# A change to a kernel

A Trainium2 kernel in raw Bass. Each change is traced through the code before it is run; then its result is given, and at the end why.

## The inputs

From the reference program:

~~~python
kernel_name = 'mk_cond_seq_d2_seqx_r4_9d95fd'
~~~

The reference program's inputs, by name, type and shape:

~~~text
x: float32 [8, 512, 256]
cond_1024: float32 [8, 256]
mask_BxS_bf1: bool [8, 512]
mask_BxS_bk0: bool [8, 512]
L0_cond_torus_dist: float32 [1, 512, 512]
L0_cond_ln1_g: float32 [256]
L0_cond_ln1_b: float32 [256]
L0_cond_Wqkv: float32 [256, 768]
L0_cond_Wout: float32 [256, 256]
L0_cond_torus_scale: float32 [16]
L0_cond_ln2_g: float32 [256]
L0_cond_ln2_b: float32 [256]
L0_cond_W1: float32 [256, 1024]
L0_cond_b1: float32 [1024]
L0_cond_W2: float32 [1024, 256]
L0_cond_b2: float32 [256]
L0_cond_Wt: float32 [256, 512]
L0_cond_bt: float32 [512]
L1_cond_qkv_w: float32 [256, 768]
L1_cond_proj_w: float32 [256, 256]
L1_cond_proj_b: float32 [256]
L1_cond_fc1_w: float32 [256, 1024]
L1_cond_fc1_b: float32 [1024]
L1_cond_fc2_w: float32 [1024, 256]
L1_cond_fc2_b: float32 [256]
L1_cond_ada1_w: float32 [256, 256]
L1_cond_ada1_b: float32 [256]
L1_cond_ada2_w: float32 [256, 1536]
L1_cond_ada2_b: float32 [1536]
~~~

## The kernel

This version passes the check below. Parts that the changes do not touch are left out, as marked.

~~~python
from contextlib import ExitStack
import concourse.bass as bass
from concourse import mybir
ALU = mybir.AluOpType
ACT = mybir.ActivationFunctionType
F32 = mybir.dt.float32
F32R = mybir.dt.float32r
U8 = mybir.dt.uint8
I32 = mybir.dt.int32
# ... lines 10 to 16 stand in the diff
    F = d["L0_cond_W1"].shape[1]
    HD = D // H
    TT = L // P
    DC = D // P
    FCH = F // P
    HG = 4
    G = H // HG
    SLOT = P // HG
    KROWS = 4 * HD
    UNITS = 2 * H
    HALF = L // 2
    GQ = 2 * G
    TILES = 2 * UNITS
# ... lines 30 to 43 left out
    STEPS = UNITS + 5
    AT_HEAD = {0: [("v", 0), ("v", 1)], 1: [("t3", 0), ("t3", 1), ("v", 2), ("v", 3)],
               2: [("t1", 0), ("t1", 1), ("wout", 0)], 3: [("wout", 1), ("wout", 2), ("wout", 3)],
               4: [("qk", 0)], 5: [("qk", 1)], 6: [("qk", 2)], 7: [("qk", 3), ("t2", 0), ("t2", 1)],
               8: [("up", 0), ("up", 1)], 9: [("up", 2), ("up", 3)], 10: [("up", 4), ("up", 5)],
               11: [("up", 6), ("up", 7)], 13: [("down", 0)], 14: [("down", 1)], 16: [("down", 2)], 18: [("down", 3)]}
# ... lines 50 to 55 stand in the diff
    TURN = 2
    ATTEND = [(0, 1, 6), (1, 3, 7), (3, 4, 8)]
    OUT = 8
# ... lines 59 to 69 left out
    for order in ORDER:
        passed = [(p, 0) for p in order if kind(p) == 1]
        for turn in range(B):
            passed += [(p, turn + kind(p)) for p in order if 0 <= turn + kind(p) < B]
# ... lines 74 to 79 left out
    for blk in range(2):
        for p in ORDER[blk]:
            for turn in range(1, B - 1):
                b = turn + kind(p)
# ... lines 84 to 87 left out
    with ExitStack() as ctx:
        def sb(name, shape, dt=F32):
            return ctx.enter_context(nc.sbuf_tensor(name, shape, dt))
# ... lines 91 to 94 left out
        x_mid = dram("x_mid", (B, L, D))
        qk_halves = dram("qk_halves", (2, B, 2, 2, D, L))
        mod_rows = dram("mod_rows", (B, 4 * D))
        flags = nc.dram_tensor("flags", (1, 1), I32, kind="Internal").ap()
        score = ctx.enter_context(nc.psum_tensor("score", [P, 2, L], F32))
        score_bank = [score[:, i, :] for i in range(2)]
# ... lines 101 to 105 left out
        w_qkv = sb("w_qkv", [P, 2, DC, 3 * D], F32R)
        w_out = sb("w_out", [P, 2, DC, D], F32R)
        w_up = sb("w_up", [P, 2, DC, F], F32R)
        w_down = sb("w_down", [P, FCH, D])
        up_bias = sb("up_bias", [P, FCH])
        down_bias = sb("down_bias", [P, D])
# ... lines 112 to 118 stand in the diff
        ab = sb("ab", [P, 2, DC, B])
        x_in_t = sb("x_in_t", [P, TT, D])
        x_res = sb("x_res", [P, TT, D])
        x_norm = sb("x_norm", [P, TT, D])
        branch = dist[:, 0:2, :].rearrange("p a (c n) -> p (a c) n", n=D)
        mod = dist[:, 2:4, :].rearrange("p a (c n) -> p (a c) n", n=D)
        feat_a = sb("feat_a", [P, 2, DC, L], F32R)
        feat_m = sb("feat_m", [P, 2, DC, L], F32R)
        qk_high = sb("qk_high", [P, 4, L], F32R)
        qk_low = sb("qk_low", [P, 4, L], F32R)
        q_rows = sb("q_rows", [KROWS + 1, 2, HG, L], F32R)
        k_rows = sb("k_rows", [KROWS + 1, 2, HG, L], F32R)
        v_ext = sb("v_ext", [P, TT, H, SLOT])
        bias = sb("bias", [P, 2, 2, L])
        shifted = sb("shifted", [P, 3, 2, L])
        probs = sb("probs", [P, RING, TT, HALF])
        head_out = sb("head_out", [P, 2, HALF])
        inv_sum = sb("inv_sum", [P, TT, HG])
        attn = sb("attn", [P, TT, D])
        hidden = sb("hidden", [P, FCH, L])
        feat_tmp = hidden[:, FCH - DC:FCH, :]
        row_max = sb("row_max", [P, 2 * TT])
# ... lines 141 to 144 left out
        mask_row = sb("mask_row", [KROWS + 1, L], U8)
        mask_neg = sb("mask_neg", [KROWS + 1, L], F32R)
# ... lines 147 to 162 left out
        early = shifted[0:B, 0:2, :, :].rearrange("p a b c -> p (a b c)")
        ada2_bias = early[:, 0:1536]
        ada = bias[0:B, :, :, :].rearrange("p a b c -> p (a b c)")[:, 0:1536]
        all_masks = probs[0:1, RING - 1, :, :].rearrange("p a b -> p (a b)").bitcast(U8)[:, 0:B * L]\
            .rearrange("p (b l) -> p b l", b=B)
        mod_out = x_res[0:B, :, :].rearrange("p a b -> p (a b)")
# ... lines 169 to 189 left out
        S = []
        for blk in range(2):
            n = {"blk": blk}
# ... lines 193 to 199 stand in the diff
                         "mean_ready0", "mean_ready1", "var_ready0", "var_ready1", "rstd_ready0", "rstd_ready1",
                         "norm_ready0", "norm_ready1", "mid_ready", "res_ready0", "res_ready1", "scaled",
                         "y_ready", "y_stored"):
                n[name] = sem(f"b{blk}_{name}")
            S.append(n)
        def after(eng, s, b, per_batch, n):
            eng.wait_ge(s, b * per_batch + n)
        def after_alone(eng, s, b, per_batch, n):
            eng.wait_ge(s, b * per_batch + n)
            if not isinstance(b, int):
                eng.sem_inc(carried, 1)
# ... lines 211 to 229 left out
        def run(eng, blk, prologue, turn, epilogue, masked=True):
            prologue()
            if blk == 0 or not masked:
                straight(turn, False)
            else:
                flag = eng.value_load(flags[0:1, 0:1], min_val=0, max_val=1)
                with eng.If(flag > 0):
                    for b in range(2):
                        turn(b, b > 0, True, False, False)
                    with eng.Fori(2, B - 2) as b:
                        turn(b, True, True, True, False)
                    for b in range(B - 2, B):
                        turn(b, True, b + 1 < B, True, False)
                with eng.Else():
                    straight(turn, True)
            epilogue()
        def straight(turn, short):
            for b in range(B):
                turn(b, b > 0, b + 1 < B, b > 1, short)
        def pieces(blk, k, b, has_back, has_front, table=None):
            for p in (table or AT_STEP[blk]).get(k, []):
                if {-1: has_back, 0: True, 1: has_front}[kind(p)]:
# ... lines 252 to 255 left out
        def _(sp):
            def load_small(dst, src):
                sp.dma_start(dst, src).then_inc(small_loaded, 16)
# ... lines 259 to 261 left out
            def load_weights(blk, pre, up_b, down, down_b):
                for dst, src in ((w_down[:, :, :], d[pre + down].rearrange("(c p) n -> p c n", p=P)),
                                 (up_bias[:, :], d[pre + up_b].rearrange("(c p) -> p c", p=P)),
                                 (down_bias[:, :], d[pre + down_b].unsqueeze(0).broadcast_to([P, D])),
                                 (out_bias[:, :], d["L1_cond_proj_b"].unsqueeze(0).broadcast_to([P, D]))):
                    sp.dma_start(dst, src).then_inc(w_loaded[blk], 16)
            with nc.allow_non_contiguous_dma(reason="small vectors laid on partitions"):
                load_small(cond_t[:, 0, :], d["cond_1024"][:, 0:P].rearrange("b p -> p b"))
                load_small(cond_t[:, 1, :], d["cond_1024"][:, P:D].rearrange("b p -> p b"))
                load_small(w_t, d["L0_cond_Wt"].rearrange("(c p) n -> p c n", p=P))
                load_small(bt_col[:, :], d["L0_cond_bt"].rearrange("(c p) -> p c", p=P))
                load_small(ln1_gb[:, 0, :], d["L0_cond_ln1_g"].rearrange("(c p) -> p c", p=P))
                load_small(ln1_gb[:, 1, :], d["L0_cond_ln1_b"].rearrange("(c p) -> p c", p=P))
                load_small(ln2_gb[:, 0, :], d["L0_cond_ln2_g"].rearrange("(c p) -> p c", p=P))
                load_small(ln2_gb[:, 1, :], d["L0_cond_ln2_b"].rearrange("(c p) -> p c", p=P))
                load_small(ada1, d["L1_cond_ada1_w"].rearrange("(c p) n -> p c n", p=P))
                load_small(ada1_col[:, :], d["L1_cond_ada1_b"].rearrange("(c p) -> p c", p=P))
# ... lines 279 to 285 stand in the diff
                sp.wait_ge(dve_consts, DVE_CONSTS)
                sp.wait_ge(pool_consts, POOL_CONSTS)
                sp.wait_ge(setup_step, SETUP_STEPS)
# ... lines 289 to 292 left out
                for blk, s in enumerate(S):
                    x_src = (d["x"], x_mid)[blk]
                    y_dst = (x_mid, out)[blk]
                    mask = (d["mask_BxS_bf1"], d["mask_BxS_bk0"])[blk]
# ... lines 297 to 299 left out
                    def load_res(b, s=s, x_src=x_src):
                        sp.dma_start(x_res[:, :, :], x_src[b].rearrange("(t p) n -> p t n", p=P))\
                            .then_inc(s["res_loaded"], 16)
                    def load_mod(b, s=s):
                        sp.dma_start(mod.rearrange("p a n -> p (a n)"),
                                     mod_rows[b].unsqueeze(0).broadcast_to([P, 4 * D])).then_inc(s["mod_loaded"], 16)
                    def load_mask(b, s=s, mask=mask, blk=blk):
                        sp.dma_start(mask_row[KROWS:KROWS + 1, :], mask[bass.ds(b, 1), :])\
                            .then_inc(s["mask_loaded"], 16)
                        if blk == 1:
                            sp.dma_start(mask_col[:, :], mask[b].rearrange("(t p) -> p t", p=P))\
                                .then_inc(s["col_loaded"], 16)
                    def store_halves(b, s=s, blk=blk):
                        for c in range(4):
# ... lines 314 to 317 left out
                            sp.dma_start(qk_halves[blk, b, 0, c % 2, rows, :], qk_high[:, c, :].bitcast(F32))\
# ... lines 319 to 321 left out
                    def load_group(b, g, s=s, blk=blk):
                        after_alone(sp, (s["halves_stored0"], s["halves_stored1"])[g // 2], b, 64, 64)
                        if g == 2:
                            sp.sem_inc(s["base_free"], 1)
                        after_alone(sp, s["mask_ready"], b, 1, 1)
                        if not isinstance(b, int) or G * b + g >= 2:
                            after_alone(sp, s["scores_ready"], b, TILES, TILES // G * (g - 1))
                        loaded = (s["group0_loaded"], s["group1_loaded"])[g % 2]
                        rows = slice(HG * HD * g, HG * HD * (g + 1))
# ... lines 331 to 337 left out
                        sp.dma_start(k_rows[KROWS:KROWS + 1, g % 2, :, :].bitcast(F32),
                                     mask_neg[KROWS:KROWS + 1, :].bitcast(F32).unsqueeze(1)
                                     .broadcast_to([1, HG, L])).then_inc(loaded, 16)
                    def store_y(b, s=s, y_dst=y_dst):
                        after_alone(sp, s["y_ready"], b, 1, 2)
                        sp.dma_start(y_dst[b].rearrange("(t p) n -> p t n", p=P), x_norm[:, :, :])\
                            .then_inc(s["y_stored"], 16)
                    def prologue(s=s, blk=blk):
                        load_x(0)
                        load_mask(0)
                        if blk == 1:
                            after_alone(sp, s["dense_ready"], 0, 0, place(1, ("t1", DC - 1), 0) + 1)
# ... lines 350 to 353 left out
                    def next_mask(b, s=s, blk=blk):
                        after_alone(sp, s["group1_loaded"], b, 2 * 9 * 16, 2 * 9 * 16)
                        after_alone(sp, s["group0_loaded"], b, 2 * 9 * 16, 2 * 9 * 16)
                        if blk == 1:
                            after_alone(sp, s["vmask_ready"], b, 1, 1)
                        load_mask(b + 1)
                    def turn0(b, has_back, has_front, s=s):
                        if has_back:
                            after_alone(sp, s["y_ready"], b, 1, 0)
                            load_res(b - 1)
                        if has_front:
                            after_alone(sp, s["norm_ready0"], b, 1, 1)
# ... lines 366 to 368 left out
                        if has_front:
# ... lines 370 to 372 left out
                        if has_back:
                            store_y(b - 1)
                        if has_front:
                            load_group(b + 1, 1)
                    def turn1(b, has_back, has_front, has_older, s=s):
                        if has_older:
                            store_y(b - 2)
                        if has_back:
                            after_alone(sp, s["y_ready"], b, 1, 0)
# ... lines 382 to 388 left out
                        if has_front:
                            store_halves(b + 1)
                        load_group(b, 3)
                        if has_front:
# ... lines 393 to 395 left out
                    def turn(b, has_back, has_front, has_older, short, blk=blk):
                        if blk == 0:
                            turn0(b, has_back, has_front)
                        else:
                            turn1(b, has_back, has_front, has_older)
                    def epilogue(s=s, blk=blk):
# ... lines 402 to 407 left out
                        if blk == 0:
                            sp.wait_ge(s["probs_used"], GQ * B + 1)
# ... lines 410 to 414 left out
                    run(sp, blk, prologue, turn, epilogue, False)
        @block.gpsimd
        def _(pool):
# ... lines 418 to 423 left out
            for blk, s in enumerate(S):
                def inverse_std(b, n, s=s):
                    after_alone(pool, s[f"mean_ready{n}"], b, 1, 1)
                    pool.tensor_scalar_add(var_eps[:, n, :], mean_var[:, n, :, 1], EPS).then_inc(s[f"var_ready{n}"], 1)
                    after(pool, s[f"var_ready{n}"], b, 1, 1)
# ... lines 429 to 437 stand in the diff
                    after_alone(pool, s["probs_used"], b, GQ, 1)
                    after_alone(pool, s["col_loaded"], b, 16, 16)
                    pool.tensor_copy(mask_colf[:, :], mask_col[:, :]).then_inc(s["col_ready"], 1)
# ... lines 441 to 452 stand in the diff
                        after(pool, s["mod_loaded"], b, 16, 16)
                    else:
                        piece_ready(pool, s, ("t2", DC - 1), b)
                    pool.tensor_tensor(x_res[:, :, :], x_res[:, :, :],
                                       mod[:, 2 * n + 1:2 * n + 2, :].broadcast_to([P, TT, D]), ALU.add)\
                        .then_inc(s[f"res_ready{n}"], 1)
                    after_alone(pool, s[f"res_ready{n}"], b, 1, 1)
# ... lines 460 to 466 stand in the diff
                        add_shift(b, 1)
                    if has_front:
                        mask(b + 2)
                        if blk == 1:
                            value_mask(b + 2)
                    if blk == 1:
                        inverse_std(b, 1)
                def prologue(blk=blk):
                    mask(0)
                    if blk == 0:
# ... lines 477 to 485 stand in the diff
                        mask(b + 1)
                        if blk == 1:
                            value_mask(b + 1)
                run(pool, blk, prologue, turn, lambda: back(B - 1, False), False)
        @block.tensor
        def _(pe):
# ... lines 492 to 504 left out
            for c in range(3):
                bank = (score_bank[0], score_bank[1], turned_bank[0])[c]
# ... lines 507 to 516 left out
            for blk, s in enumerate(S):
# ... lines 518 to 524 left out
                def down_chunks(b, first, last, s=s, blk=blk):
                    for n in range(first, last):
# ... lines 527 to 533 left out
                        mm = pe.matmul(dense_bank[bank_of(blk, piece)][:, 0:D], hidden[:, c, P * i:P * i + P],
# ... lines 535 to 537 left out
                def dense(piece, b, s=s, blk=blk):
# ... lines 539 to 562 left out
                    elif name == "qk":
                        col = D * (i % 2) + P * (i // 2)
                        mm = products(bank[:, :], [(halves(w_qkv, c, slice(col, col + P)), halves(feat_a, c, every))
                                                   for c in range(DC)])
                    elif name == "v":
                        mm = products(bank[:, 0:D], [(halves(feat_a, c, tokens),
                                                      halves(w_qkv, c, slice(2 * D, 3 * D))) for c in range(DC)])
                    elif name == "t3":
                        mm = transposes(bank, attn, i)
                    elif name == "wout":
                        mm = products(bank[:, 0:D], [(halves(feat_m, c, tokens), halves(w_out, c, slice(0, D)))
                                                     for c in range(DC)])
                    elif name == "t2":
                        mm = transposes(bank, x_norm if blk == 0 else x_res, i)
# ... lines 577 to 580 left out
                def scores(b, u, s=s):
                    g, half, j = u // 8, u // 4 % 2, u % 4
# ... lines 583 to 585 left out
                    for i in range(2):
# ... lines 587 to 589 left out
                        pe.matmul(score_bank[t % 2][:, :], q_rows[:, g % 2, j, q0:q0 + P],
                                  k_rows[:, g % 2, j, :], start=True, stop=True).then_inc(s["scores_ready"], 1)
                def turn_unit(b, u, s=s):
                    after(pe, s["shifted_ready"], b, UNITS, u + 1)
                    for pair in range(2):
# ... lines 595 to 601 left out
                        mm.then_inc(s["turned_ready"], 1)
                def attend(b, gq, key_tiles, s=s, blk=blk):
# ... lines 604 to 617 left out
                    if key_tiles[-1] == TT - 1:
                        mm.then_inc(s["probs_used"], 1)
# ... lines 620 to 626 left out
                def head_scores_of(b, h, s=s):
# ... lines 628 to 636 left out
                    mm.then_inc(s["scores_ready"], TT)
                def turn_head(b, h, s=s):
                    after(pe, s["scores_used"], b, TILES, TT * h + TT + 2)
                    after(pe, s["probs_ready"], b, TILES, max(TT * (h - 1) + 2, 2))
                    for t in range(TT):
                        mm = pe.transpose(turned_bank[h % 2][:, P * t:P * t + P],
                                          shifted[:, h % 3, 0, P * t:P * t + P], ident[:, :])
                    mm.then_inc(s["turned_ready"], TT)
                def attend_heads(b, g, s=s):
# ... lines 646 to 648 left out
                    after(pe, s["probs_ready"], b, TILES, TT * HG * (g + 1) + 2)
                    after(pe, s["head_out_ready"], b, GQ, 2 * g + 1)
                    for j in range(HG):
                        mm = pe.matmul(pv_bank[SLOT * j:SLOT * j + SLOT, :], v_ext[:, TT - 1, HG * g + j, :],
                                       head_probs[:, (HG * g + j) % RING, :], start=True, stop=True,
                                       skip_group_check=True)
                    mm.then_inc(s["probs_used"], 2)
# ... lines 656 to 661 left out
                def short_turn(b, has_back, has_front):
                    for k in range(HEAD_STEPS):
                        if k < H:
                            head_scores_of(b, k)
                        if 1 <= k <= H:
                            turn_head(b, k - 1)
                        if k >= 5 and (k - 5) % HG == 0:
                            attend_heads(b, (k - 5) // HG)
                        if k >= 6 and (k - 6) % HG == 0:
                            heads_to_tokens(b, (k - 6) // HG)
                        for piece, of in pieces(1, k, b, has_back, has_front, AT_HEAD):
                            dense(piece, of)
                        if has_back and k in DOWN_HEAD:
                            down_chunks(b - 1, *DOWN_HEAD[k])
                def turn(b, has_back, has_front, has_older, short, blk=blk):
                    if short:
                        short_turn(b, has_back, has_front)
                        return
                    for k in range(STEPS):
                        if k < UNITS:
                            scores(b, k)
                        for first, last, lag in ATTEND:
                            if k >= lag and (k - lag) % 4 == 0 and (k - lag) // 4 < GQ:
                                attend(b, (k - lag) // 4, range(first, last))
                        if TURN <= k < TURN + UNITS:
                            turn_unit(b, k - TURN)
                        if k >= OUT + 2 and (k - OUT - 2) % 4 == 0:
                            to_tokens(b, (k - OUT - 2) // 4)
                        for piece, of in pieces(blk, k, b, has_back, has_front):
                            dense(piece, of)
                        if has_back and k in DOWN_STEP[blk]:
                            down_chunks(b - 1, *DOWN_STEP[blk][k])
                    for gq in range(GQ):
                        if OUT + 2 + 4 * gq >= STEPS:
                            to_tokens(b, gq)
# ... lines 697 to 705 left out
                run(pe, blk, prologue, turn, epilogue)
        @block.scalar
        def _(act):
# ... lines 709 to 715 left out
            for c in range(DC):
                act.activation(u_t[:, c, :], dense_bank[1][:, B * c:B * c + B], ACT.Silu,
                               bias=ada1_col[:, c:c + 1]).then_inc(silu_ready, 1)
# ... lines 719 to 721 left out
            for blk, s in enumerate(S):
                if blk == 1:
                    act.wait_ge(w_loaded[blk], 16 * W_LOADS)
                def dense(piece, b, s=s, blk=blk):
                    name, i = piece
                    bank = dense_bank[bank_of(blk, piece)]
                    if name in ("t1", "t2", "t3"):
                        piece_ready(act, s, piece, b)
                        high = (feat_a if name == "t1" else feat_m)[:, 0, i, :]
                        if blk == 0 and name != "t3":
                            factor, offset = ((ab[:, x, i, bass.ds(b, 1)] if name == "t1" else ln2_gb[:, x, i:i + 1])
                                              for x in range(2))
                            act.activation(feat_tmp[:, i, :], bank[:, :], ACT.Identity, scale=factor, bias=offset)\
# ... lines 735 to 738 left out
                            act.activation(high, bank[:, :], ACT.Copy).then_inc(s[name + "_high"], 1)
                    elif name == "qk":
                        piece_ready(act, s, piece, b)
# ... lines 742 to 748 stand in the diff
                                after(act, s["col_ready"], b, 1, 1)
                            after(act, s["probs_used"], b, GQ, 1)
                        piece_ready(act, s, piece, b)
                        act.activation(v_ext[:, i, :, 0:HD], bank[:, 0:D].rearrange("p (h e) -> p h e", h=H),
                                       ACT.Copy, scale=1.0 if blk == 0 else mask_colf[:, i:i + 1])\
                            .then_inc(used(s, piece), 1)
                    elif name == "up":
                        piece_ready(act, s, piece, b)
                        act.activation(hidden[:, i, :], bank[:, :], ACT.Gelu_apprx_tanh if blk == 0 else ACT.Gelu,
                                       bias=up_bias[:, i:i + 1]).then_inc(used(s, piece), 1)
# ... lines 759 to 767 stand in the diff
                    elif u >= RING and (u - RING) % HG == 0:
                        after(act, s["probs_used"], b, GQ, 1 + (u - RING) // HG + 1)
                    for pair in range(2):
                        z = 2 * u + pair
                        after(act, s["turned_ready"], b, TILES, z + 1)
                        act.activation(probs[:, u % RING, 2 * pair:2 * pair + 2, :],
                                       turned_bank[z % 2][:, :].rearrange("p (a c) -> p a c", a=2), ACT.Exp)\
                            .then_inc(s["probs_ready"], 1)
                def take_out(b, gq, s=s):
                    after(act, s["probs_used"], b, GQ, gq + 1 + 1)
# ... lines 778 to 780 left out
                def head_exp(b, h, s=s):
                    if h == 0:
                        after(act, s["probs_used"], b, GQ, 1)
                    elif h >= RING and (h - RING) % HG == 0:
                        after(act, s["probs_used"], b, GQ, 1 + 2 * ((h - RING) // HG + 1))
                    after(act, s["turned_ready"], b, TILES, TT * h + TT)
                    act.activation(head_probs[:, h % RING, :], turned_bank[h % 2][:, :], ACT.Exp)\
                        .then_inc(s["probs_ready"], TT)
                def take_heads_out(b, g, s=s):
                    after(act, s["probs_used"], b, GQ, 2 * g + 2 + 1)
                    after(act, s["attn_ready"], b, GQ, 2 * g + 2)
                    act.activation(all_out, pv_bank[:, :], ACT.Copy).then_inc(s["head_out_ready"], 2)
                def short_turn(b, has_back, has_front):
                    for k in range(HEAD_STEPS):
                        if 1 <= k <= H:
                            head_exp(b, k - 1)
                        if k >= 5 and (k - 5) % HG == 0:
                            take_heads_out(b, (k - 5) // HG)
                        for piece, of in pieces(1, k, b, has_back, has_front, AT_HEAD):
                            dense(piece, of)
                def turn(b, has_back, has_front, has_older, short, blk=blk):
# ... lines 802 to 819 stand in the diff
                def prologue(blk=blk):
                    for piece in ORDER[blk]:
                        if kind(piece) == 1:
# ... lines 823 to 829 left out
                run(act, blk, prologue, turn, epilogue)
        @block.vector
        def _(dve):
            steps = 0
            def step(ins):
                nonlocal steps
                steps += 1
                ins.then_inc(setup_step, 1)
                dve.wait_ge(setup_step, steps)
# ... lines 839 to 843 left out
            dve.memset(no_bias[:, :], 0.0).then_inc(dve_consts, 1)
            step(dve.memset(v_ext[:, :, :, :], 0.0))
            dve.memset(v_ext[:, :, :, HD], 1.0).then_inc(dve_consts, 1)
            dve.memset(q_rows[KROWS:KROWS + 1, :, :, :].bitcast(F32), 1.0).then_inc(dve_consts, 1)
            for s in S:
                for name, n in (("base_free", 1), ("scores_used", 2), ("bias_used", 2),
                                ("probs_ready", 2), ("probs_used", 1), ("head_out_ready", 1), ("attn_ready", 2),
# ... lines 851 to 857 stand in the diff
            step(dve.tensor_scalar_add(tp[:, 0:2, :], tp[:, 0:2, :], 1.0))
            step(dve.tensor_tensor(ab[:, 0, :, :], tp[:, 0:2, :],
                                   ln1_gb[:, 0, :].unsqueeze(2).broadcast_to([P, DC, B]), ALU.mult))
            step(dve.tensor_tensor(ab[:, 1, :, :], tp[:, 0:2, :],
                                   ln1_gb[:, 1, :].unsqueeze(2).broadcast_to([P, DC, B]), ALU.mult))
            step(dve.tensor_tensor(ab[:, 1, :, :], ab[:, 1, :, :], tp[:, 2:4, :], ALU.add))
            low_weights(0)
            for c in range(3):
                dve.wait_ge(ada_ready, c + 1)
                bank = (score_bank[0], score_bank[1], turned_bank[0])[c]
                step(dve.tensor_tensor(ada[:, L * c:L * c + L], bank[0:B, :], ada2_bias[:, L * c:L * c + L], ALU.add))
            for n in range(2):
                shift, scale, gate = (ada[:, (3 * n + m) * D:(3 * n + m + 1) * D] for m in range(3))
                step(dve.scalar_tensor_tensor(out=mod_out[:, 2 * n * D:(2 * n + 1) * D], in0=scale, scalar=1.0,
                                              in1=gate, op0=ALU.add, op1=ALU.mult))
                step(dve.tensor_tensor(mod_out[:, (2 * n + 1) * D:(2 * n + 2) * D], shift, gate, ALU.mult))
            step(dve.tensor_reduce(early_max[:, :], all_masks[:, :, 0:EARLY], mybir.AxisListType.X, ALU.max))
            step(dve.tensor_reduce(early_any[:, :], early_max[:, :], mybir.AxisListType.X, ALU.max))
            step(dve.tensor_copy(early_flag[:, :], early_any[:, :]))
            assert steps == SETUP_STEPS
            dve.wait_ge(setup_done, 1)
            for blk, s in enumerate(S):
                def norm_stats(b, n, src, s=s):
                    for t in range(TT):
                        ins = dve.bn_stats(stats[:, n, t, :], src[:, t, :])
                    ins.then_inc(s[f"stats_ready{n}"], 1)
                    after_alone(dve, s[f"stats_ready{n}"], b, 1, 1)
                    for t in range(TT):
                        ins = dve.bn_aggr(mean_var[:, n, t, :], stats[:, n, t, :])
                    ins.then_inc(s[f"mean_ready{n}"], 1)
                def norm_apply(b, n, src, s=s):
                    after(dve, s[f"rstd_ready{n}"], b, 1, 1)
                    for t in range(TT):
                        ins = dve.tensor_scalar(x_norm[:, t, :], src[:, t, :], mean_var[:, n, t, 0:1],
                                                rstd[:, n, t:t + 1], ALU.subtract, ALU.mult)
                    ins.then_inc(s[f"norm_ready{n}"], 1)
                def modulate(b, n, out_t, done, s=s):
                    after(dve, s[f"norm_ready{n}"], b, 1, 1)
                    dve.tensor_tensor(x_norm[:, :, :], x_norm[:, :, :],
                                      mod[:, 2 * n:2 * n + 1, :].broadcast_to([P, TT, D]), ALU.mult)\
# ... lines 898 to 900 left out
                    dve.tensor_tensor(out_t, x_norm[:, :, :], x_res[:, :, :], ALU.add).then_inc(s[done], 1)
                def norm(what, n, b, s=s, blk=blk):
# ... lines 903 to 910 left out
                    elif blk == 0:
                        if what == "stats":
                            for t in range(2):
                                piece_read(dve, s, ("wout", 2 + t), b)
                            norm_stats(b, 1, x_res)
                        else:
# ... lines 917 to 920 left out
                            norm_apply(b, 1, x_res)
                    elif n == 0:
# ... lines 923 to 926 left out
                        else:
                            after(dve, s["y_stored"], b, 16, 16)
                            norm_apply(b, 0, branch)
                            modulate(b, 0, x_res[:, :, :], "mid_ready")
# ... lines 931 to 938 left out
                def dense(piece, b, s=s, blk=blk):
# ... lines 940 to 947 left out
                        else:
                            dve.tensor_tensor(feat[:, 1, i, :], bank[:, :], feat[:, 0, i, :].bitcast(F32),
                                              ALU.subtract).then_inc(used(s, piece), 1)
# ... lines 951 to 957 stand in the diff
                        if i == 0 and blk == 0:
                            after(dve, s["res_loaded"], b, 16, 16)
                        piece_ready(dve, s, piece, b)
# ... lines 961 to 968 stand in the diff
                        if i == TT - 1 and blk == 0:
                            for t in range(2):
                                piece_read(dve, s, ("down", 2 + t), b)
# ... lines 972 to 983 stand in the diff
                        t = 2 * u + i
                        after(dve, s["scores_used"], b, TILES, t + 1 + 2)
                        ins = dve.tensor_scalar(shifted[:, u % 3, i, :], shifted[:, u % 3, i, :],
                                                row_max[:, t % 4:t % 4 + 1], None, ALU.subtract)
                        ins.then_inc(s["bias_used"] if i == 0 else s["shifted_ready"], 1)
                def divide(b, gq, s=s):
# ... lines 990 to 994 left out
                    for i in range(2):
                        ins = dve.tensor_tensor(attn[:, t0 + i, HG * HD * g:HG * HD * (g + 1)]
                                                .rearrange("p (j e) -> p j e", j=HG), heads[:, i, :, 0:HD],
                                                inv_sum[:, i, :].unsqueeze(2).broadcast_to([P, HG, HD]), ALU.mult)
                    ins.then_inc(s["attn_ready"], 1)
                def shift_head(b, h, s=s):
                    peak = row_max[:, TT * (h % 2):TT * (h % 2) + TT]
                    after(dve, s["scores_ready"], b, TILES, TT * h + TT)
                    dve.tensor_reduce(peak, head_scores, mybir.AxisListType.X, ALU.max).then_inc(s["bias_used"], 2)
                    after(dve, s["bias_used"], b, UNITS, 2 * h + 2 + 2)
                    dve.tensor_tensor(shifted[:, h % 3, 0, :].rearrange("p (t k) -> p t k", t=TT), head_scores,
                                      peak.unsqueeze(2).broadcast_to([P, TT, P]), ALU.subtract)\
                        .then_inc(s["scores_used"], TT)
                    dve.sem_inc(s["shifted_ready"], 2)
                def divide_heads(b, g, s=s):
# ... lines 1010 to 1013 left out
                    dve.tensor_tensor(attn[:, :, HG * HD * g:HG * HD * (g + 1)].rearrange("p t (j e) -> p t j e", j=HG),
                                      heads[:, :, :, 0:HD],
                                      inv_sum[:, :, :].unsqueeze(3).broadcast_to([P, TT, HG, HD]), ALU.mult)\
                        .then_inc(s["attn_ready"], 2)
                def short_turn(b, has_back, has_front, has_older):
                    for k in range(HEAD_STEPS):
                        if k < H:
                            shift_head(b, k)
                        if k >= 6 and (k - 6) % HG == 0:
                            if k == 6 and has_back:
                                piece_ready(dve, S[1], ("t3", DC - 1), b - 1)
                            divide_heads(b, (k - 6) // HG)
                        for piece, of in pieces(1, k, b, has_back, has_front, AT_HEAD):
                            dense(piece, of)
                        if k in HEAD_NORM:
                            what, n = HEAD_NORM[k]
                            if has_older if n == 1 else has_back:
                                norm(what, n, b - 1 - n)
                    if has_back:
                        norm("stats", 1, b - 1)
                def turn(b, has_back, has_front, has_older, short, blk=blk, s=s):
                    if short:
                        short_turn(b, has_back, has_front, has_older)
                        return
                    for k in range(STEPS):
                        if k < UNITS:
                            shift_scores(b, k)
                        if k >= OUT + 3 and (k - OUT - 3) % 4 == 0:
                            if k == OUT + 3 and has_back:
                                piece_ready(dve, s, ("t3", DC - 1), b - 1)
                            divide(b, (k - OUT - 3) // 4)
                        for piece, of in pieces(blk, k - 1, b, has_back, has_front):
                            dense(piece, of)
                        for what, n in NORM_STEP[blk].get(k, []):
                            ahead = blk == 0 and n == 0
                            older = blk == 1 and what == "norm" and n == 1
                            if has_front if ahead else has_older if older else has_back:
                                norm(what, n, b + 1 if ahead else b - 2 if older else b - 1)
                    for gq in range(GQ):
                        if OUT + 3 + 4 * gq >= STEPS:
                            divide(b, gq)
                    for piece, of in pieces(blk, STEPS - 1, b, has_back, has_front):
                        dense(piece, of)
                    if has_back:
                        for what, n in NORM_STEP[blk].get(STEPS, []):
                            norm(what, n, b - 1)
# ... lines 1060 to 1079 left out
                        norm("stats", 1, B - 1)
                        norm("norm", 1, B - 1)
                run(dve, blk, prologue, turn, epilogue)
# ... lines 1083 to 1089 stand in the diff
        'L1_cond_proj_b', 'L1_cond_fc1_w', 'L1_cond_fc1_b', 'L1_cond_fc2_w', 'L1_cond_fc2_b', 'L1_cond_ada1_w',
        'L1_cond_ada1_b', 'L1_cond_ada2_w', 'L1_cond_ada2_b']
def kernel(**inputs):
# ... lines 1093 to 1105 left out
~~~

## The check

Each version is built for the chip and then run in the instruction-level simulator with its race detector on. The run must end, and the outputs must be finite and agree with the reference within bounds. A version can fail by a data race, a semaphore race, a deadlock, NaN or inf, wrong values, a read of memory that it has not written, or a refusal by the build. The simulator fills memory that was never written with NaN and refuses most reads of bytes that still belong to an earlier tile. The race detector takes semaphore waits and drains, with what follows from them, as order. Queue order serves between TensorE's matmuls and transposes, except in the row-tile case below; on another engine it does not order a compute instruction's write after an earlier compute instruction's read, whatever the distance. It also counts as data races, when nothing orders them, two engines on one PSUM bank and 32-partition quadrant, reads included; two matmuls from different row tiles of one tiling mode into one bank and quadrant; and two Pool instructions in which different Q7 cores both read or both write the same 16 partitions, the cores being counted from each operand's start partition. A wait on an engine's compute instruction covers its earlier compute instructions. Most reads of SBUF or PSUM bytes last written under another tensor's name are refused, padding included.

## Change 1, to the kernel above

~~~diff
--- before.py
+++ after.py
@@ -10,7 +10,7 @@
 P = 128
 EPS = 1e-5
 PAD = 1e30
-QUERY_SCALE = 0.25
+QUERY_SCALE = (-0.25, 0.25)
 def build(nc, d, out):
     B, L, D = d["x"].shape
     H = d["L0_cond_torus_scale"].shape[0]
@@ -50,6 +50,10 @@
     HEAD_STEPS = H + 3
     DOWN_HEAD = {12: (0, 6), 13: (6, 12), 14: (12, 17), 15: (17, 21), 16: (21, 25), 17: (25, 28), 18: (28, 32)}
     HEAD_NORM = {1: ("norm", 1), 3: ("stats", 0), 5: ("norm", 0)}
+    def bias_by_act(u):
+        return u % 4 == 3
+    ADD_BIAS = {14: 0, 15: 1, 16: 2, 17: 3}
+    NORM_AT = (2, 11)
     DOWN_STEP = [{25: (0, 2), 26: (2, 5), 27: (5, 8), 28: (8, 12), 29: (12, 14), 30: (14, 17), 31: (17, 20),
                   32: (20, 24), 33: (24, 26), 34: (26, 29), 35: (29, 32)},
                  {25 + n: (4 * n, 4 * n + 4) for n in range(FCH)}]
@@ -112,7 +116,7 @@
         out_bias = sb("out_bias", [P, D])
         ident = sb("ident", [P, P])
         minus_half = sb("minus_half", [P, TT])
-        neg_scale = sb("neg_scale", [P, H])
+        scale = sb("scale", [P, H])
         dist = sb("dist", [P, TT, L])
         no_bias = sb("no_bias", [P, L])
         ln2_gb = sb("ln2_gb", [P, 2, DC])
@@ -193,7 +197,7 @@
             for name in ("x_loaded", "res_loaded", "mask_loaded", "mask_ready", "col_loaded", "col_ready",
                          "vmask_ready", "mod_loaded", "halves_stored0", "halves_stored1", "base_free",
                          "group0_loaded", "group1_loaded", "scores_ready", "scores_used",
-                         "bias_ready", "bias_used", "shifted_ready", "turned_ready", "probs_ready", "probs_used",
+                         "bias_ready", "bias_by_act", "bias_used", "shifted_ready", "turned_ready", "probs_ready", "probs_used",
                          "head_out_ready", "token_ready", "inv_ready", "attn_ready", "dense_ready",
                          "dense_used0", "dense_used1", "t1_high", "t2_high", "t3_high", "qk_high", "t1_low", "t2_low",
                          "stats_ready0", "stats_ready1",
@@ -279,7 +283,7 @@
                 load_small(ada2, d["L1_cond_ada2_w"].rearrange("(c p) n -> p c n", p=P))
                 load_small(ada2_bias, d["L1_cond_ada2_b"].unsqueeze(0).broadcast_to([B, 6 * D]))
                 load_small(all_masks, d["mask_BxS_bk0"].unsqueeze(0))
-                load_small(neg_scale[:, :], d["L0_cond_torus_scale"].unsqueeze(0).broadcast_to([P, H]))
+                load_small(scale[:, :], d["L0_cond_torus_scale"].unsqueeze(0).broadcast_to([P, H]))
                 load_small(dist[:, :, :], d["L0_cond_torus_dist"][0].rearrange("(t p) k -> p t k", p=P))
                 load_raw_weights(0, "L0_cond_", "Wqkv", "Wout", "W1")
                 load_weights(0, "L0_cond_", "b1", "W2", "b2")
@@ -429,9 +433,24 @@
                     pool.tensor_tensor(rstd[:, n, :], var_eps[:, n, :], minus_half[:, :], ALU.pow)\
                         .then_inc(s[f"rstd_ready{n}"], 1)
                     after_alone(pool, s[f"rstd_ready{n}"], b, 1, 1)
+                def make_bias(b, u, s=s):
+                    g, half, j = u // 8, u // 4 % 2, u % 4
+                    h = HG * g + j
+                    if b * UNITS + u >= 2:
+                        after(pool, s["scores_used"], b, TILES, 2 * u)
+                    pool.tensor_scalar(bias[:, u % 2, :, :], dist[:, 2 * half:2 * half + 2, :], scale[:, h:h + 1], 0.0,
+                                       ALU.mult, ALU.add).then_inc(s["bias_ready"], 1)
+                def subtract_max(b, u, s=s):
+                    for i in range(2):
+                        t = 2 * u + i
+                        after(pool, s["scores_used"], b, TILES, t + 1 + 2)
+                        ins = pool.tensor_scalar(shifted[:, u % 3, i, :], shifted[:, u % 3, i, :], -1.0,
+                                                 row_max[:, t % 6:t % 6 + 1], ALU.mult, ALU.add)
+                    ins.then_inc(s["shifted_ready"], 1)
                 def mask(b, s=s, blk=blk):
                     after_alone(pool, s["mask_loaded"], b, 16, 16)
-                    pool.tensor_scalar(mask_neg[KROWS:KROWS + 1, :], mask_row[KROWS:KROWS + 1, :], PAD, -PAD,
+                    pad = -PAD if blk == 0 else PAD
+                    pool.tensor_scalar(mask_neg[KROWS:KROWS + 1, :], mask_row[KROWS:KROWS + 1, :], pad, -pad,
                                        ALU.mult, ALU.add).then_inc(s["mask_ready"], 1)
                     after_alone(pool, s["mask_ready"], b, 1, 1)
                 def value_mask(b, s=s):
@@ -441,12 +460,10 @@
                     after_alone(pool, s["col_ready"], b, 1, 1)
                     pool.tensor_copy(v_ext[:, :, :, HD], mask_colf[:, :].unsqueeze(2).broadcast_to([P, TT, H]))\
                         .then_inc(s["vmask_ready"], 1)
-                def add_bias(b, s=s):
+                def add_bias(b, t, s=s):
                     after(pool, s["norm_ready1"], b, 1, 1)
-                    pool.tensor_tensor(x_res[:, :, :], x_res[:, :, :],
-                                       down_bias[:, :].unsqueeze(1).broadcast_to([P, TT, D]), ALU.add)\
+                    pool.tensor_tensor(x_res[:, t, :], x_res[:, t, :], down_bias[:, :], ALU.add)\
                         .then_inc(s["res_ready1"], 1)
-                    after_alone(pool, s["res_ready1"], b, 1, 1)
                 def add_shift(b, n, s=s):
                     if n == 0:
                         after(pool, s["res_loaded"], b, 16, 16)
@@ -460,7 +477,8 @@
                 def back(b, has_front, blk=blk):
                     if blk == 0:
                         inverse_std(b, 1)
-                        add_bias(b)
+                        for t in range(TT):
+                            add_bias(b, t)
                     else:
                         add_shift(b, 0)
                         inverse_std(b, 0)
@@ -477,9 +495,24 @@
                         inverse_std(0, 0)
                     else:
                         value_mask(0)
-                def turn(b, has_back, has_front, has_older, short, blk=blk):
-                    if has_front and blk == 0:
-                        inverse_std(b + 1, 0)
+                def turn(b, has_back, has_front, has_older, short, blk=blk, s=s):
+                    if blk == 0:
+                        make_bias(b, 0)
+                        make_bias(b, 1)
+                        for k in range(UNITS):
+                            subtract_max(b, k)
+                            if k + 2 < UNITS and not bias_by_act(k + 2):
+                                make_bias(b, k + 2)
+                            if k == NORM_AT[0] and has_front:
+                                inverse_std(b + 1, 0)
+                            if k == NORM_AT[1] and has_back:
+                                inverse_std(b - 1, 1)
+                            if k in ADD_BIAS and has_back:
+                                add_bias(b - 1, ADD_BIAS[k])
+                            if k == 18 and has_front:
+                                after(pool, s["bias_ready"], b, UNITS - UNITS // 4, k + 3 - (k + 3) // 4)
+                                mask(b + 1)
+                        return
                     if has_back:
                         back(b - 1, has_front)
                     else:
@@ -742,7 +775,7 @@
                         if i == 0:
                             after(act, s["base_free"], b, 1, 1)
                         act.activation(qk_high[:, i, :], bank[:, :], ACT.Copy,
-                                       scale=QUERY_SCALE if i % 2 == 0 else 1.0).then_inc(s["qk_high"], 1)
+                                       scale=QUERY_SCALE[blk] if i % 2 == 0 else 1.0).then_inc(s["qk_high"], 1)
                     elif name == "v":
                         if i == 0:
                             if blk == 1:
@@ -759,9 +792,10 @@
                 def make_bias(b, u, s=s):
                     g, half, j = u // 8, u // 4 % 2, u % 4
                     h = HG * g + j
-                    after(act, s["bias_used"], b, UNITS, u + 1)
+                    if b * UNITS + u >= 2:
+                        after(act, s["scores_used"], b, TILES, 2 * u)
                     act.activation(bias[:, u % 2, :, :], dist[:, 2 * half:2 * half + 2, :], ACT.Copy,
-                                   scale=neg_scale[:, h:h + 1]).then_inc(s["bias_ready"], 1)
+                                   scale=scale[:, h:h + 1]).then_inc(s["bias_by_act"], 1)
                 def exps(b, u, s=s):
                     if u == 0:
                         after(act, s["probs_used"], b, GQ, 1)
@@ -802,18 +836,15 @@
                     if short:
                         short_turn(b, has_back, has_front)
                         return
-                    if blk == 0:
-                        make_bias(b, 0)
-                        make_bias(b, 1)
                     for k in range(STEPS):
                         if k >= OUT and (k - OUT) % 4 == 0:
                             take_out(b, (k - OUT) // 4)
                         for piece, of in pieces(blk, k, b, has_back, has_front):
                             dense(piece, of)
-                        if blk == 0 and k + 2 < UNITS:
-                            make_bias(b, k + 2)
                         if 1 <= k <= UNITS:
                             exps(b, k - 1)
+                        if blk == 0 and k + 2 < UNITS and bias_by_act(k + 2):
+                            make_bias(b, k + 2)
                     for gq in range(GQ):
                         if OUT + 4 * gq >= STEPS:
                             take_out(b, gq)
@@ -851,7 +882,6 @@
                                 ("dense_used0", 1), ("dense_used1", 1), ("y_ready", 1), ("y_stored", 16)):
                     dve.sem_inc(s[name], n)
             dve.wait_ge(small_loaded, 16 * SMALL_LOADS)
-            step(dve.tensor_scalar_mul(neg_scale[:, :], neg_scale[:, :], -1.0))
             dve.wait_ge(tp_ready, 1)
             step(dve.tensor_tensor(tp[:, :, :], dense_bank[0][:, 0:4 * B].rearrange("p (c b) -> p c b", c=4),
                                    bt_col[:, :].unsqueeze(2).broadcast_to([P, 4, B]), ALU.add))
@@ -951,7 +981,7 @@
                     elif name == "qk":
                         after(dve, s["qk_high"], b, 4, i + 1)
                         dve.scalar_tensor_tensor(out=qk_low[:, i, :], in0=bank[:, :],
-                                                 scalar=QUERY_SCALE if i % 2 == 0 else 1.0,
+                                                 scalar=QUERY_SCALE[blk] if i % 2 == 0 else 1.0,
                                                  in1=qk_high[:, i, :].bitcast(F32), op0=ALU.mult,
                                                  op1=ALU.subtract).then_inc(used(s, piece), 1)
                     elif name == "wout":
@@ -961,8 +991,8 @@
                         dst, other = (x_res[:, i, :], x_res[:, i, :]) if blk == 0 else (branch[:, i, :], out_bias[:, :])
                         dve.tensor_tensor(dst, other, bank[:, 0:D], ALU.add).then_inc(used(s, piece), 1)
                     elif name == "down":
-                        if i == 0 and blk == 0:
-                            after(dve, s["res_ready1"], b, 1, 1)
+                        if blk == 0:
+                            after(dve, s["res_ready1"], b, TT, i + 1)
                         piece_ready(dve, s, piece, b)
                         dst, other = (x_norm[:, i, :], x_res[:, i, :]) if blk == 0 else (branch[:, i, :], down_bias[:, :])
                         dve.tensor_tensor(dst, other, bank[:, 0:D], ALU.add).then_inc(used(s, piece), 1)
@@ -972,12 +1002,22 @@
                             dve.sem_inc(s["y_ready"], 1)
                 def shift_scores(b, u, s=s, blk=blk):
                     if blk == 0:
-                        after(dve, s["bias_ready"], b, UNITS, u + 1)
+                        if bias_by_act(u):
+                            after(dve, s["bias_by_act"], b, UNITS // 4, u // 4 + 1)
+                        else:
+                            after(dve, s["bias_ready"], b, UNITS - UNITS // 4, u + 1 - (u + 1) // 4)
+                    if blk == 0:
+                        for i in range(2):
+                            t = 2 * u + i
+                            after(dve, s["scores_ready"], b, TILES, t + 1)
+                            dve.tensor_tensor_reduce(shifted[:, u % 3, i, :], score_bank[t % 2][:, :],
+                                                     bias[:, u % 2, i, :], 1.0, 3.0e38, ALU.add, ALU.min,
+                                                     row_max[:, t % 6:t % 6 + 1]).then_inc(s["scores_used"], 1)
+                        return
                     for i in range(2):
                         t = 2 * u + i
                         after_alone(dve, s["scores_ready"], b, TILES, t + 1)
-                        dve.tensor_tensor_reduce(shifted[:, u % 3, i, :], score_bank[t % 2][:, :],
-                                                 bias[:, u % 2, i, :] if blk == 0 else no_bias[:, :],
+                        dve.tensor_tensor_reduce(shifted[:, u % 3, i, :], score_bank[t % 2][:, :], no_bias[:, :],
                                                  1.0, -3.0e38, ALU.add, ALU.max, row_max[:, t % 4:t % 4 + 1])\
                             .then_inc(s["scores_used"], 1)
                     for i in range(2):
@@ -1083,7 +1123,7 @@
 SMALL_LOADS = 15
 POOL_CONSTS = 3
 DVE_CONSTS = 3
-SETUP_STEPS = 2 + 5 + 3 + 4 + 3
+SETUP_STEPS = 1 + 5 + 3 + 4 + 3
 _INS = ['x', 'cond_1024', 'mask_BxS_bf1', 'mask_BxS_bk0', 'L0_cond_torus_dist', 'L0_cond_ln1_g', 'L0_cond_ln1_b',
         'L0_cond_Wqkv', 'L0_cond_Wout', 'L0_cond_torus_scale', 'L0_cond_ln2_g', 'L0_cond_ln2_b', 'L0_cond_W1',
         'L0_cond_b1', 'L0_cond_W2', 'L0_cond_b2', 'L0_cond_Wt', 'L0_cond_bt', 'L1_cond_qkv_w', 'L1_cond_proj_w',
~~~

### Trace

1. Hunks in order.
   - `QUERY_SCALE` becomes a pair (block 0 negative).
   - Tables `bias_by_act`, `ADD_BIAS`, `NORM_AT` appear.
   - `neg_scale` becomes `scale`, with its negation step removed and `SETUP_STEPS` reduced by one.
   - New semaphore `bias_by_act`.
   - Pool gains `make_bias` (writes `bias`) and `subtract_max` (in place on `shifted`, reads `row_max[:, t % 6]`).
   - `mask` flips its sign in block 0.
   - `add_bias` is split per `t` and loses its closing wait.
   - The Pool turn interleaves all of this with `inverse_std` and `mask`.
   - ACT makes only units u%4==3, after `exps`.
   - DVE block 0 reduces with `ALU.min` and leaves the subtraction to Pool.
   - `down` waits `res_ready1` at TT per batch.

2. Sizes. A score bank of L fp32 and `tokens` tiles of P give L=512, TT=4. A scale of 0.25 fits HD=16, and D=256 fits the 1536-wide ada, so H=16, UNITS=32, TILES=64, STEPS=37. `row_max` has 2*TT=8 columns, so t%6 stays inside.

3. Is the arithmetic still the same? In block 0 q carries -0.25 in both `qk_high` and `qk_low`. The mask row is `mask*(-PAD)+PAD`: 0 for a kept key, +PAD for a masked one. The ones row of `q_rows` is not scaled. The bias is +scale*dist. The tile therefore holds the negative of the old score. The min is minus the old max, and `-1.0*shifted + row_max` is old score minus old max. The initial 3.0e38 exceeds PAD. Block 1 keeps 0.25, PAD, `max` and -3.0e38. The values agree.

4. Operand legality. Pool touches `bias`, `dist`, `scale`, `shifted`, `row_max`, all SBUF; the Trainium skill's PSUM page bars Pool from PSUM, and none is touched. DVE's reduction has one PSUM input and one SBUF input, within that page's limit of one.

5. First touch of `bias`. During setup, DVE uses it as `ada`. `make_bias(0,0)` and `(0,1)` skip their wait, since `b * UNITS + u >= 2` is false. What orders them after setup? The Pool prologue runs `inverse_std(0, 0)`, which waits `mean_ready0`. DVE signals that only after `assert steps == SETUP_STEPS` and its `small_loaded` wait. The 15 small loads include `scale` and `dist`, so both reuse and inputs are covered. ACT's first bias, u=3, waits `scores_used` 6, which comes after that.
   - Setup steps: one `step` went (`neg_scale`), and the constant went from 2 to 1. Consistent.

6. Reuse of `bias[:, u % 2]`. Seed 2 in `scores_used`, wait b*64+2u: tiles below 2u-2 done, i.e. unit u-2 read.
   - u=3: value 6 means tiles 0..3, unit 1 read.
   - u=31: 62 means tiles to 59, unit 29.
   - Batch 1, u=0: 64 means tiles to 61, unit 30, same slot.

   Writes by Pool and ACT into slot 1 alternate through the same DVE read. DVE's counts: u=2 wants 3-0=3 from Pool; u=4 wants 5-1=4 (units 0,1,2,4); u=30 wants 31-7=24, the full batch. ACT: u=31 wants 8. All match 24 and 8 per batch.

7. Reuse of `shifted[u % 3]` and `row_max`. Pool reads after `scores_used` >= t+3, which with seed 2 is tile t done. It signals `shifted_ready` on the i=1 instruction, covering i=0. PE `turn_unit(u)` waits for that. DVE's next write of the slot (u+3) waits `scores_ready` of unit u+3, issued at PE step u+3, while `turn_unit(u)` is issued at step u+2. PE completes in order, so the slot is free, and Pool has finished reading the two row maxima. Across batches: unit 0 uses columns 0,1, last used by unit 30; `scores(b+1,0)` follows all of turn b on PE. Into block 1 the same chain holds.

8. Different Q7 cores. `mask` works on partition KROWS=64 from start partition 64, so core 0 writes there, while full-height Pool instructions write 64..79 by core 4. An ordering wait is needed on both sides. Before: at k=18 Pool waits `bias_ready` for 21-5=16, the count after `make_bias(20)`, the latest Pool instruction; it covers `subtract_max(18)` and `add_bias`. After: `mask` ends by waiting `mask_ready`.

9. What did the removed `after_alone(pool, s["res_ready1"], ...)` guard? At the end of block 0, four `add_bias` instructions are followed by block 1's `mask(0)` with only a `mask_loaded` wait. That load is issued by SP after block 0's epilogue. SP must there store batch B-1, because turns store only b-1, and `store_y` waits `y_ready`. DVE raises that after `down` i=3, which waited `res_ready1` at 4B. So the adds are complete before SP loads the mask. The epilogue lines are left out, but the last store can be nowhere else.

10. `add_bias(b,t)` and `down`. `after(dve, s["res_ready1"], b, TT, i + 1)` with t in order 0..3 gives row i. `norm_ready1` precedes the write, so `norm_apply`'s reads of `x_res` are done. The next `load_res` follows `y_ready`, which follows these reads.

11. Cycles through ACT. At step k (k%4==1) ACT runs `exps(k-1)` before bias k+2. That exp needs `turn_unit(k-1)` at PE step k+1, hence Pool's subtraction k-1 and scores k+1, whose banks need DVE unit k. DVE does pieces of step k at step k+1. Nothing there needs unit k+2. With k=1: bias 3 waits exp 0, which needs unit 0 subtracted and PE up to step 2; DVE can run through unit 2. No cycle. ACT's `probs_used` wait refers to earlier attends.

12. Cycles through Pool. At k=2 Pool waits `mean_ready0` of b+1 having made biases to 4, so DVE must reach those statistics by step 4. At k=11, biases to 13 exist; at k=14, to 16. `NORM_STEP` is left out, so these margins cannot be checked. At k=18 `mask(b+1)` needs SP's `next_mask(b)`, which waits group 3, which waits 32 tiles, unit 15: already scored. Whether SP's unseen lines put anything later ahead of it is not visible; `store_y(b - 1)` is printed after that region. No printed line shows a cycle.

13. Other waits. `bias_used` in block 0 loses its increments, and its visible waiter, ACT `make_bias`, goes with them. In block 1 it is unchanged. `dist` reuse in block 1 follows PE's `t1`, after the last transposes, hence after every bias.

14. Weighing. The riskiest new access is Pool's in-place write of `shifted` with its reads of `row_max`, closed by `after(pe, s["shifted_ready"], b, UNITS, u + 1)` and PE order. The remaining risk is a deadlock if the hidden norm schedule does not fit `NORM_AT`. The forecast is a pass.

Verdict before the run: it passes the check (chance of passing: 74 in 100).

### Result

The version passed the check. It also gave the right result on a Trainium2 chip.

## Why change 1 passed

A near version failed with a data race:

~~~text
RaceCondition: Serialization hazard (Pool instruction with Q7 core 4 reading SBUF partitions 64-79 then Pool instruction with Q7 core 0 reading SBUF partitions 64-79): the earlier instruction is Pool instruction #67 and engine Pool is only synchronized with Pool instructions through #66 when the current instruction issues; two Q7 cores both reading, or both writing, the same 16 SBUF partitions at the same time can corrupt data and hang the Pool engine (seen on trn2 hardware). Make the Pool engine wait for the earlier instruction's completion before it issues the current one.
Earlier instruction:
[cut]
~~~

From that version to this one:

~~~diff
--- before.py
+++ after.py
@@ -511,5 +511,5 @@
                                 add_bias(b - 1, ADD_BIAS[k])
                             if k == 18 and has_front:
-                                after(pool, s["shifted_ready"], b, UNITS, k + 1)
+                                after(pool, s["bias_ready"], b, UNITS - UNITS // 4, k + 3 - (k + 3) // 4)
                                 mask(b + 1)
                         return
~~~

The riskiest place is the Pool `mask(b + 1)` inserted at k == 18. `mask` reads and writes one row starting at partition 64, so Q7 core 0 serves it, while full-height Pool instructions have core 4 on partitions 64-79. The message states the rule: Pool must wait for the earlier instruction's completion before two cores both read, or both write, the same 16 partitions.

Just before it, Pool runs `subtract_max(b, 18)` and then, since 20 % 4 is not 3, `make_bias(b, 20)`, which reads `dist` over all partitions. The printed wait on `bias_ready` is 21 - 5 = 16 within the batch. Pool makes units 0 to 20 except 3, 7, 11, 15 and 19, so the sixteenth is exactly `make_bias(20)`. That wait also covers the earlier subtractions and `add_bias`.

The near version waited for `shifted_ready` at k + 1 = 19, met by `subtract_max(18)`. That fits "only synchronized ... through #66", with #67 likely `make_bias(20)`: core 4 reading 64-79, then core 0 reading it in `mask`. The message does not print the pair. After the insertion, `mask` itself waits for `mask_ready` before Pool goes on. The chip run gave the right result; the near version on a chip was not run.

The trace in hindsight. Step 8 decided it: it named the core 4 and core 0 overlap, counted 21 - 5 = 16, and saw that `make_bias(20)` is the last Pool instruction before `mask`. Steps 9 (block 0's epilogue store), 12 (`NORM_STEP`, part of SP's turn) and 13 (the order of `dist` reuse) rest on left-out lines. The pass settles, for the checked run, step 12's open doubts: `NORM_AT` and the mask load at k = 18 do not deadlock. Step 9's handover into block 1's `mask(0)` also raised no race.

To carry over. When a one-row Pool instruction starting at a non-zero partition is moved among full-height Pool instructions, check that a wait (directly or through other engines) or an explicit drain ahead of it covers the last Pool instruction issued before it, not only an earlier one, and that the next Pool instruction is ordered after it in the same way.
